# A change to a kernel

A Trainium2 kernel in raw Bass for eight cores. Each change is traced through the code before it is run; then its result is given, and at the end why.

## The inputs

From the reference program:

~~~python
kernel_name = 'mk_sandwich_d1_jaxref_1024_83c07e'
def setup_inputs(seed: int = 0):
    np.random.seed(seed)
    _w = jnp.asarray
    def _L0_attn_setup():
        import jax, jax.numpy as jnp
        import numpy as np
        D_MODEL = 1024
        NUM_HEADS = 16
        WINDOW = 128
        DISP = WINDOW // 2
        SHIFTED = True
        NEG = -9000000000000000.0
        def _create_mask(w):
            m = np.ones((w, w), dtype=np.float32)
            m[:DISP, -DISP:] = 0.0
            m[-DISP:, :DISP] = 0.0
            return jnp.asarray(m)
        key = jax.random.key(seed)
        ks = jax.random.split(key, 5)
        b, s, d = (4, 8192, D_MODEL)
        sc = 1.0 / np.sqrt(d)
        return {'x': jax.random.normal(ks[0], (b, s, d), jnp.float32), 'w_qkv': jax.random.normal(ks[1], (d, 3 * d), jnp.float32) * sc, 'b_qkv': jax.random.normal(ks[2], (3 * d,), jnp.float32) * 0.02, 'w_o': jax.random.normal(ks[3], (d, d), jnp.float32) * sc, 'b_o': jax.random.normal(ks[4], (d,), jnp.float32) * 0.02}
    _L0_attn_in = _L0_attn_setup()
    def _L0_ffn_setup():
        import jax, jax.numpy as jnp
        import numpy as np
        B, S, D = (2, 2048, 1024)
        I = 512
        E = 16
        TOP_K = 2
        def _mlp(x, wg, wu, wd):
            return jnp.einsum('bsi,id->bsd', jax.nn.silu(x @ wg) * (x @ wu), wd)
        key = jax.random.key(seed)
        ks = jax.random.split(key, 10)
        sc_d = 1.0 / np.sqrt(D)
        sc_i = 1.0 / np.sqrt(I)
        return {'x': jax.random.normal(ks[0], (B, S, D), dtype=jnp.float32), 'gate_w': jax.random.normal(ks[1], (D, E), dtype=jnp.float32) * sc_d, 'gate_b': jnp.zeros((E,), dtype=jnp.float32), 'shared_wg': jax.random.normal(ks[2], (D, I), dtype=jnp.float32) * sc_d, 'shared_wu': jax.random.normal(ks[3], (D, I), dtype=jnp.float32) * sc_d, 'shared_wd': jax.random.normal(ks[4], (I, D), dtype=jnp.float32) * sc_i, 'experts_wg': jax.random.normal(ks[5], (E, D, I), dtype=jnp.float32) * sc_d, 'experts_wu': jax.random.normal(ks[6], (E, D, I), dtype=jnp.float32) * sc_d, 'experts_wd': jax.random.normal(ks[7], (E, I, D), dtype=jnp.float32) * sc_i}
    _L0_ffn_in = _L0_ffn_setup()
    _d = {
        "L0_attn_x": _L0_attn_in["x"],
        "L0_attn_w_qkv": _L0_attn_in["w_qkv"],
        "L0_attn_b_qkv": _L0_attn_in["b_qkv"],
        "L0_attn_w_o": _L0_attn_in["w_o"],
        "L0_attn_b_o": _L0_attn_in["b_o"],
        "L0_ffn_gate_w": _L0_ffn_in["gate_w"],
        "L0_ffn_gate_b": _L0_ffn_in["gate_b"],
        "L0_ffn_shared_wg": _L0_ffn_in["shared_wg"],
        "L0_ffn_shared_wu": _L0_ffn_in["shared_wu"],
        "L0_ffn_shared_wd": _L0_ffn_in["shared_wd"],
        "L0_ffn_experts_wg": _L0_ffn_in["experts_wg"],
        "L0_ffn_experts_wu": _L0_ffn_in["experts_wu"],
        "L0_ffn_experts_wd": _L0_ffn_in["experts_wd"],
    }
    _x0 = _d["L0_attn_x"]
    _d["L0_attn_x"] = jax.random.normal(jax.random.fold_in(jax.random.key(seed), 1), (8, 4096, 1024), dtype=_x0.dtype)
    del _x0
    return _d
~~~

## The kernel

This version passes the check below. Parts that the changes do not touch are left out, as marked.

~~~python
from contextlib import ExitStack
import numpy as np
import concourse.bass as bass
import concourse.mybir as mybir
F32 = mybir.dt.float32
HALF = mybir.dt.float16
I32 = mybir.dt.int32
U8 = mybir.dt.uint8
NPHALF = np.float16
AF = mybir.ActivationFunctionType
ALU = mybir.AluOpType
AX = mybir.AxisListType
D = 1024
NE = 16
DI = 512
NQ = 2
ST = 128 * NQ
NSEG = 2 * NQ
NSLOT = 4
NCH = 24
NX = 7
GB = 4
C_REV, C_THR, C_LOW = 0, 16, 48
NCF = 304
NJ = 80
NOH = 6
OB = 4
WBLOCKS = (0, 2, 1, 3, 4, 5)
NWST = 4
SH_SLOT = (NE + 1) % NSLOT
NYB = 5
NXB = 6
NOB = 3
def build(ntok):
    nc = bass.Bass("TRN2", target_bir_lowering=False)
    NT = ntok // 128
    NG = NT // NQ
    NTILE = 2 * NT + NE - 1
    NSTEP = NTILE - NSLOT + 1
    NSB = 16
    EARLY = [0, 2, 0, 4, 0, 6] + [4 * (gi % 2) for gi in range(6, NSB)]
    NSH = NT
    xh = nc.dram_tensor("x", [ntok, D], F32, kind="ExternalInput")
    wqkv = nc.dram_tensor("wqkv", [6, 128, 8, 512], F32, kind="ExternalInput")
    wo = nc.dram_tensor("wo", [128, 8, D], F32, kind="ExternalInput")
    gatew = nc.dram_tensor("gatew", [D, NE], F32, kind="ExternalInput")
    swg = nc.dram_tensor("swg", [128, 8 * DI], F32, kind="ExternalInput")
    swu = nc.dram_tensor("swu", [128, 8 * DI], F32, kind="ExternalInput")
    swd = nc.dram_tensor("swd", [128, 4 * D], F32, kind="ExternalInput")
    ewg = nc.dram_tensor("ewg", [NE, 128, 8 * DI], F32, kind="ExternalInput")
    ewu = nc.dram_tensor("ewu", [NE, 128, 8 * DI], F32, kind="ExternalInput")
    ewd = nc.dram_tensor("ewd", [NE, 128, 4 * D], F32, kind="ExternalInput")
    bqk = nc.dram_tensor("bqk", [128, 16], F32, kind="ExternalInput")
    bvcol = nc.dram_tensor("bvcol", [128, 8], F32, kind="ExternalInput")
    borow = nc.dram_tensor("borow", [1, D], F32, kind="ExternalInput")
    gbrow = nc.dram_tensor("gbrow", [1, NE], F32, kind="ExternalInput")
    consth = nc.dram_tensor("consth", [128, 512 + ntok // 128], HALF, kind="ExternalInput")
    constf = nc.dram_tensor("constf", [128, NCF], F32, kind="ExternalInput")
    outh = nc.dram_tensor("out", [ntok, D], F32, kind="ExternalOutput")
    x2h = nc.dram_tensor("x2h", [ntok, D], F32)
    z2h = nc.dram_tensor("z2h", [ntok, D], HALF)
    yh = nc.dram_tensor("yh", [NTILE * 128, D], F32)
    scr = nc.dram_tensor("scr", [NE + 1, 128, NCH * 512], HALF)
    ctx = ExitStack()
    ctx_a = ExitStack()
    ctx_b = ExitStack()
    ctx_r = ExitStack()
    def sb(name, shape, dt, stack=ctx):
        return stack.enter_context(nc.sbuf_tensor(name, shape, dt))
    def sem(name):
        return ctx.enter_context(nc.semaphore(name))
# ... lines 72 to 85 left out
    t_flag = sb("t_flag", [128, NJ], I32)
    bnst = sb("bnst", [128, 2, 6], F32)
    mv = sb("mv", [128, 2, 2], F32)
    mva = sb("mva", [128, 6, 2], F32)
    ngm = sb("ngm", [128, 6], F32)
    rsa = sb("rsa", [128, 4], F32)
    nma = sb("nma", [128, 4], F32)
    epsc = sb("epsc", [128, 1], F32)
    st4 = sb("st4", [128, 6], F32)
    nm4, rstd4, nmr4 = st4[:, 0:2], st4[:, 2:4], st4[:, 4:6]
    ids = cst[:, 0:128]
    ustr = cst[:, 128:256]
    ones = cst[:, 256:384]
    iota = cst[:, 384:512]
    val = cst[:, 512:512 + NT]
    wqkv_sb = sb("wqkv_sb", [128, 8, 3 * D], HALF, ctx_a)
    wo_sb = sb("wo_sb", [128, 8, D], HALF, ctx_a)
    xr = sb("xr", [128, NX, D], F32, ctx_a)
    z1_tm = sb("z1_tm", [128, 2, D], HALF, ctx_a)
    z1_fm = sb("z1_fm", [128, 8, ST], HALF, ctx_a)
    qf = sb("qf", [128, 8, ST], HALF, ctx_a)
    kf = sb("kf", [128, 8, ST], HALF, ctx_a)
    vt = sb("vt", [128, NQ, D], HALF, ctx_a)
    of = sb("of", [128, 8, ST], HALF, ctx_a)
    ctx_f = ExitStack()
    bobf = sb("bobf", [128, D], F32, ctx_f)
    ctx_f.close()
    z2_tm = sb("z2_tm", [128, 2, D], HALF, ctx_a)
    sm = sb("sm", [128, 2, 512], F32, ctx_a)
    psb = sb("psb", [128, 2, 512], HALF, ctx_a)
    pts = sb("pts", [128, 2, 512], HALF, ctx_a)
    bvm = sb("bvm", [128, 8, 128], HALF, ctx_a)
    bobs = sb("bobs", [128, D], HALF, ctx_a)
    esel = sb("esel", [128, 128], HALF, ctx_a)
    gatew_sb = sb("gatew_sb", [128, 8, NE], HALF, ctx_a)
    bqk_sb = sb("bqk_sb", [128, 16], F32, ctx_a)
    bqk8 = sb("bqk8", [128, 8], F32, ctx_a)
    bvc = sb("bvc", [128, 8], F32, ctx_a)
    mx = sb("mx", [128, 2, 8], F32, ctx_a)
    ssum = sb("ssum", [128, 8], F32, ctx_a)
    rr = sb("rr", [128, 8], F32, ctx_a)
    glr = sb("glr", [128, 2, GB * NQ, NE], F32, ctx_a)
    gl = sb("gl", [128, GB * NQ, NE], F32, ctx_a)
    ge = sb("ge", [128, GB * NQ, NE], F32, ctx_a)
    m1 = sb("m1", [128, GB * NQ], F32, ctx_a)
    m2 = sb("m2", [128, GB * NQ], F32, ctx_a)
    mi = sb("mi", [128, GB * NQ], F32, ctx_a)
    den = sb("den", [128, GB * NQ], F32, ctx_a)
    cnt = sb("cnt", [128, NT, NE], HALF, ctx_a)
    cum = sb("cum", [128, NT + 1, NE], HALF, ctx_a)
    z2_room = ExitStack()
    z2_fm = sb("z2_fm", [128, NT // 4, 8, 512], HALF, z2_room)
    z2_room.close()
    wst = sb("wst", [128, NWST, 8, 512], F32, ctx_a)
    ctx_a.close()
    wslot = sb("wslot", [128, NSLOT, NCH * 1024], U8, ctx_b)
    hss = sb("hss", [128, 4, 4, 512], HALF, ctx_b)
# ... lines 143 to 148 left out
    ysb = sb("ysb", [128, 3, D], F32, ctx_b)
    ctx_b.close()
    sb("route_room", [128, NSLOT, NCH * 1024], U8, ctx_r)
    sb("route_room2", [128, 16384], U8, ctx_r)
    ctx_o = ExitStack()
    sb("zt_room", [128, 4, D], HALF, ctx_o)
    big = sb("big", [128, NJ * NE], F32, ctx_o)
    ctx_o.close()
    oh_row = sb("oh_row", [128, NOH, OB, 128], HALF, ctx_r)
    oh_val = sb("oh_val", [128, NOH, OB, NJ], HALF, ctx_r)
# ... lines 159 to 180 left out
    psa = ctx.enter_context(nc.psum_tensor("PSA", [128, 8, 512], F32))
    PS = psa.ap()
    PSH = psa.ap().bitcast(HALF)
    s_cst = sem("s_cst")
    s_bias = sem("s_bias")
# ... lines 186 to 231 left out
    s_z1 = sem("s_z1")
    s_z1fm = sem("s_z1fm")
    s_vev = sem("s_vev")
    s_t2 = sem("s_t2")
    s_gl = sem("s_gl")
    s_z2 = sem("s_z2")
# ... lines 238 to 244 left out
    s_bvm = sem("s_bvm")
    s_bob = sem("s_bob")
    s_sub = sem("s_sub")
    s_p = sem("s_p")
# ... lines 249 to 262 left out
    s_eps = sem("s_eps")
    s_sel = sem("s_sel")
    s_wcd = sem("s_wcd")
    s_wca = sem("s_wca")
    def kpf(s):
        return s.rearrange("(k p) f -> p k f", p=128)
    def flat(t):
        return t.rearrange("p a b -> p (a b)")
    def rows(dram, t, n):
        return dram[128 * t:128 * (t + n), :].rearrange("(q p) d -> p q d", p=128)
    def n_of(j, ring):
        return j // ring + 1
    def prog_gpsimd(gp):
        gp.memset(epsc[:, :], 1e-5).then_inc(s_eps, 1)
        for r in range(NWST):
            gp.wait_ge(s_wst[r], 16 * n_of(5 - (5 - r) % NWST, NWST))
        gp.dma_start(out=wo_sb[:, :, :], in_=wo[:, :, :]).then_inc(s_wo_ld, 16)
        gp.dma_start(out=gatew_sb[:, :, :], in_=kpf(gatew)).then_inc(s_gw, 16)
        gp.memset(bobs[:, :], 0.0)
        gp.memset(esel[:, :], 0.0)
        gp.drain()
        gp.memset(esel[0:1, :], 1.0)
        gp.memset(esel[32:33, :], 1.0).then_inc(s_sel, 1)
        def convert(e, lo, src):
            return gp.dma_start(out=scr[e][:, lo:lo + 4096].rearrange("p (a f) -> p a f", f=2048),
                                in_=src.rearrange("p (a f) -> p a f", f=2048))
        convert(NE, 0, swg[:, :]).then_inc(s_cvs, 16)
        convert(NE, 4096, swu[:, :]).then_inc(s_cvs, 16)
        convert(NE, 8192, swd[:, :]).then_inc(s_cvs, 16)
        for e in range(NE):
            s_conv = s_conv0 if e < NSLOT else s_conv1
            if e == NE - 2:
                gp.wait_ge(s_shw, 16)
            elif e == NE - 1:
                gp.wait_ge(s_w0[0], 16)
            elif e >= 1:
                gp.wait_ge(s_x2, NQ * e)
            convert(e, 0, ewg[e]).then_inc(s_conv, 16)
            convert(e, 4096, ewu[e]).then_inc(s_conv, 16)
            convert(e, 8192, ewd[e]).then_inc(s_conv, 16)
        for r in range(2):
            gp.wait_ge(s_z2st[r], 16 * (NT // 2))
        gp.wait_ge(s_idx, 1)
        for j in range(NTILE):
            if j >= 4:
                gp.wait_ge(s_zt, j - 3)
            gp.indirect_dma_start(
                out=zt[:, j % 4, :], out_offset=None, in_=z2h[:, :],
                in_offset=bass.IndirectOffsetOnAxis(ap=idx[:, j:j + 1], axis=0)).then_inc(s_zg[j % 4], 16)
        for r in range(3):
            gp.wait_ge(s_yst[r], 16 * n_of(NTILE - 1 - (NTILE - 1 - r) % 3, 3))
        def fetch(t):
            gp.indirect_dma_start(
                out=y1b[:, t % NYB, :], out_offset=None, in_=yh[:, :],
                in_offset=bass.IndirectOffsetOnAxis(ap=posi[:, 0, t:t + 1], axis=0)).then_inc(s_y1[t % NYB], 16)
            gp.indirect_dma_start(
                out=y2b[:, t % NYB, :], out_offset=None, in_=yh[:, :],
                in_offset=bass.IndirectOffsetOnAxis(ap=posi[:, 1, t:t + 1], axis=0)).then_inc(s_y2[t % NYB], 16)
        for t in range(NYB):
            fetch(t)
        for t in range(NT):
            if t + NYB < NT:
                gp.wait_ge(s_fa, t + 1)
                fetch(t + NYB)
            gp.wait_ge(s_o, t + 1)
            gp.wait_ge(s_x2l[t % NXB], 16 * n_of(t, NXB))
            gp.tensor_tensor(out=ob[:, t % NOB, :], in0=ob[:, t % NOB, :], in1=x2b[:, t % NXB, :],
                             op=ALU.add).then_inc(s_fin, 1)
    def prog_sync(sp):
        def load_x(t):
            sp.dma_start(out=xr[:, t % NX, :], in_=xh[128 * t:128 * (t + 1), :]
                         ).then_inc(s_x[t % NX], 16)
        def load_w(b):
            if b >= NWST:
                sp.wait_ge(s_wcd, b - NWST + 1)
                sp.wait_ge(s_wca, b - NWST + 1)
            sp.dma_start(out=wst[:, b % NWST, :, :], in_=wqkv[WBLOCKS[b]]
                         ).then_inc(s_wst[b % NWST], 16)
        load_x(0)
        load_x(1)
        sp.dma_start(out=cst[:, :], in_=consth[:, :]).then_inc(s_cst, 16)
        sp.dma_start(out=bqk_sb[:, :], in_=bqk[:, :]).then_inc(s_cst, 16)
        for b in range(4):
            load_w(b)
        load_x(2)
        load_x(3)
        load_w(4)
        load_w(5)
        sp.dma_start(out=cf[:, :], in_=constf[:, :]).then_inc(s_bias, 16)
        sp.dma_start(out=gbb[:, :], in_=gbrow.ap().broadcast_to([128, NE])).then_inc(s_bias, 16)
        sp.dma_start(out=bvc[:, :], in_=bvcol[:, :]).then_inc(s_bias, 16)
        sp.dma_start(out=bobf[0:1, :], in_=borow[:, :]).then_inc(s_bias, 16)
        sp.dma_start(out=bobf[32:33, :], in_=borow[:, :]).then_inc(s_bias, 16)
        for t in range(4, NX):
            load_x(t)
        for t in range(NT):
            if t == NT - 2 * NQ:
                sp.wait_ge(s_cvs, 48)
                sp.wait_ge(s_v, 4 * NG)
                sp.dma_start(out=wslot[:, 0, 0:16384].bitcast(HALF), in_=scr[NE][:, 0:8192]
                             ).then_inc(s_shw, 16)
            if t == NT - NQ:
                sp.wait_ge(s_conv0, 16 * 3 * NSLOT)
                sp.dma_start(out=wslot[:, 1, :].bitcast(HALF), in_=scr[0]).then_inc(s_w0[0], 16)
            sp.wait_ge(s_x2, t + 1)
            sp.dma_start(out=x2h[128 * t:128 * (t + 1), :], in_=xr[:, t % NX, :]
                         ).then_inc(s_x2st[t % 4], 16)
            sp.wait_ge(s_z2, t + 1)
            sp.dma_start(out=z2h[128 * t:128 * (t + 1), :], in_=z2_tm[:, t % 2, :]
                         ).then_inc(s_z2st[t % 2], 16)
            if t + NX < NT:
# ... lines 374 to 378 left out
        sp.dma_start(out=wslot[:, 2, :].bitcast(HALF), in_=scr[1]).then_inc(s_w0[1], 16)
        sp.dma_start(out=wslot[:, 3, :].bitcast(HALF), in_=scr[2]).then_inc(s_w0[2], 16)
        sp.dma_start(out=wslot[:, 0, 16384:24576].bitcast(HALF), in_=scr[3][:, 8192:12288]
                     ).then_inc(s_w3d, 16)
        sp.wait_ge(s_su, NSB)
        sp.dma_start(out=wslot[:, 0, 0:16384].bitcast(HALF), in_=scr[3][:, 0:8192]
                     ).then_inc(s_w0[3], 16)
# ... lines 386 to 415 left out
        def load_x2(t):
            sp.dma_start(out=x2b[:, t % NXB, :], in_=x2h[128 * t:128 * (t + 1), :]
                         ).then_inc(s_x2l[t % NXB], 16)
# ... lines 419 to 428 left out
    def prog_tensor(pe):
        def mm8(out, lhs, rhs):
            last = None
            for kc in range(8):
                last = pe.matmul(out, lhs(kc), rhs(kc), start=(kc == 0), stop=(kc == 7))
            return last
        def z1_tr(g, q):
# ... lines 436 to 442 left out
            elif q == 0 and g == 1:
                pe.wait_ge(s_z1fm, 2)
            else:
                pe.wait_ge(s_z1fm, t)
            for c in range(8):
                last = pe.transpose(PSH[:, 4, 128 * c:128 * c + 128],
                                    z1_tm[:, t % 2, 128 * c:128 * c + 128], ids)
            last.then_inc(s_tr1, 1)
        def qk(g, c):
            if c == 0:
                pe.wait_ge(s_z1fm, NQ * (g + 1))
            if c >= 2:
                pe.wait_ge(s_qkev, 16 * g + 2 * c - 2)
            elif g >= 1:
                pe.wait_ge(s_vev, 4 * (g - 1) + 3 + c)
            for which in range(2):
                off = 1024 * which + 128 * c
                last = mm8(PS[:, c % 2, ST * which:ST * which + ST],
                           lambda kc: wqkv_sb[:, kc, off:off + 128], lambda kc: z1_fm[:, kc, :])
            last.then_inc(s_qk, 1)
        def v_half(g, vi):
            half, q = vi // 2, vi % 2
            if vi < 2:
                pe.wait_ge(s_qkev, 16 * g + 14 + 2 * vi)
            else:
                pe.wait_ge(s_vev, 4 * g + vi - 1)
            mm8(PS[:, vi % 2, :], lambda kc: z1_fm[:, kc, 128 * q:128 * q + 128],
                lambda kc: wqkv_sb[:, kc, 2048 + 512 * half:2048 + 512 * half + 512]
                ).then_inc(s_v, 1)
# ... lines 472 to 488 left out
        def p_tr(g, p):
            pe.wait_ge(s_p, 4 * g + p + 1)
            if p == 0:
                if g + 1 < NG:
                    pe.wait_ge(s_z1fm, NQ * (g + 2))
                else:
                    pe.wait_ge(s_yfm, NQ * (g - 1))
# ... lines 496 to 504 left out
        def pv(g, p, parity):
# ... lines 506 to 513 left out
            for ci in range(2):
                c = 2 * p + ci
                for s in range(parity, NSEG, 2):
                    tq = s // 2
                    for hp in range(2):
                        last = pe.matmul(
                            PS[64 * hp:64 * hp + 64, 5, ST * ci + 64 * s:ST * ci + 64 * s + 64],
                            vt[64 * parity:64 * parity + 64, tq,
                               128 * c + 64 * hp:128 * c + 64 * hp + 64],
                            pts[64 * parity:64 * parity + 64, p % 2,
                                ST * ci + 128 * tq + 64 * hp:ST * ci + 128 * tq + 64 * hp + 64],
                            start=True, stop=True, tile_position=(64 * parity, 64 * hp))
            last.then_inc(s_pva if parity == 0 else s_pv, 1)
        def out_proj(t, jh):
            g, q = t // NQ, t % NQ
            bank = 6 if t + 1 < NT else 2
            if jh == 0:
                pe.wait_ge(s_of, 4 * (g + 1))
                if t == 0:
                    pe.wait_ge(s_bob, 1)
                elif t + 1 < NT:
                    pe.wait_ge(s_x2, t)
                else:
                    pe.wait_ge(s_sh, 2)
                if q == 0 and g >= 1:
                    pe.wait_ge(s_gl, g)
            pe.matmul(PS[:, bank + jh, :], esel[:, :], bobs[:, 512 * jh:512 * jh + 512],
                      start=True, stop=False)
            for c in range(8):
                last = pe.matmul(PS[:, bank + jh, :], of[:, c, 128 * q:128 * q + 128],
                                 wo_sb[:, c, 512 * jh:512 * jh + 512], start=False,
                                 stop=(c == 7))
            if jh == 1:
                last.then_inc(s_wo, 1)
        def z2_tr(t):
            pe.wait_ge(s_z2, t + 1)
            g, q = t // NQ, t % NQ
            bank = 4 if t + NQ < NT else 7
            if g + 1 < NG:
                pe.wait_ge(s_ptev, 4 * (g + 1) + 3 + q)
            elif q == 0:
                pe.wait_ge(s_x2, t + 1)
            else:
                pe.wait_ge(s_yfm, t)
            for c in range(8):
                last = pe.transpose(PSH[:, bank, 128 * c:128 * c + 128],
                                    z2_tm[:, t % 2, 128 * c:128 * c + 128], ids)
            last.then_inc(s_tr2, 1)
        def gate(g):
            pe.wait_ge(s_yfm, NQ * (g + 1))
            pe.wait_ge(s_x2, NQ * (g + 1))
            if g == 0:
                pe.wait_ge(s_gw, 16)
            for q in range(NQ):
                t = NQ * g + q
                last = mm8(PS[:, 6, NE * q:NE * q + NE],
                           lambda kc: z2_fm[:, t // 4, kc, 128 * (t % 4):128 * (t % 4) + 128],
                           lambda kc: gatew_sb[:, kc, :])
            last.then_inc(s_gate, 1)
        z1_tr(0, 0)
        z1_tr(0, 1)
        def have_w(n):
            pe.wait_ge(s_wcd, n)
            pe.wait_ge(s_wca, n)
# ... lines 578 to 588 left out
        v_half(0, 3)
        def shared_up(gi, slot, bank, halves=(0, 1)):
            sg, i = gi // 4, gi % 4
            for which in halves:
                base = 8192 * which + 256 * i
                last = mm8(PS[:, bank + which, :],
                           lambda k: wslot[:, slot, base + 1024 * k:base + 1024 * k + 256].bitcast(HALF),
                           lambda k: z2_fm[:, sg, k, :])
            if 1 in halves:
                last.then_inc(s_su, 1)
        def shared_early(gi, halves=(0, 1)):
            if gi == 0:
                pe.wait_ge(s_vev, 4 * NG)
                pe.wait_ge(s_shw, 16)
            elif EARLY[gi] in EARLY[:gi]:
                pe.wait_ge(s_sh, gi - EARLY[gi - 1::-1].index(EARLY[gi]))
            elif EARLY[gi] == 2:
                pe.wait_ge(s_sub, 4 * NG)
            elif EARLY[gi] == 4:
                pe.wait_ge(s_of, 4 * NG)
                pe.wait_ge(s_yfm, NT - NQ)
            else:
                pe.wait_ge(s_gl, NG)
                pe.wait_ge(s_yfm, NT)
            shared_up(gi, 0, EARLY[gi], halves)
# ... lines 614 to 708 left out
        shared_early(5)
        pe.wait_ge(s_cnt, NG // GB + 1)
        pe.matmul(PS[:, 2, :], ustr, flat(cnt[:, :, :]), start=True, stop=False)
        pe.matmul(PS[:, 2, :], ones, flat(cum[:, 0:NT, :]), start=False, stop=True)
        pe.matmul(PS[:, 3, 0:NE], ones, cum[:, NT, :], start=True, stop=True).then_inc(s_rank, 1)
        def token_of_row(n):
            pe.wait_ge(s_oh, n + 1)
            for q in range(OB):
                t = (OB * n + q) % NT
                lhs = oh_row[:, n % NOH, q, :]
                last = pe.matmul(PS[:, 6, 0:NJ], lhs, oh_val[:, n % NOH, q, :],
                                 start=(OB * n + q == 0), stop=(OB * n + q == 2 * NT - 1))
                if t >= 16:
                    last = pe.matmul(PS[:, 7, 0:NJ], lhs, oh_til[:, n % NOH, q, :],
                                     start=(OB * n + q == 16), stop=(OB * n + q == 2 * NT - 1))
            last.then_inc(s_ix, 1)
# ... lines 725 to 733 left out
        def z_tr(j):
            pe.wait_ge(s_zg[j % 4], 16 * n_of(j, 4))
            if j >= 1:
                pe.wait_ge(s_zfm, j)
            else:
                pe.wait_ge(s_sh, NSB)
            for c in range(8):
                last = pe.transpose(PSH[:, 0, 128 * c:128 * c + 128],
                                    zt[:, j % 4, 128 * c:128 * c + 128], ids)
            last.then_inc(s_zt, 1)
        def weights_of(j):
            pe.reg_load(r_slot, t_slot[0:1, j:j + 1])
            return pe.snap(r_slot, min_val=0, max_val=NSLOT - 1)
        def chunk(v_slot, i):
            ch = wslot[:, bass.ds(v_slot, 1), 1024 * i:1024 * (i + 1)]
            return ch.rearrange("p a f -> p (a f)").bitcast(HALF)
        def address_of(mm):
            return bass.RegisterHandle(mm.ins.ins[0].regref, pe.engine)
# ... lines 752 to 769 left out
        def up_second(j, v_slot):
            for k in range(4, 8):
                for which in range(2):
                    mm = pe.matmul(PS[:, 2 + 2 * (j % 2) + which, :],
                                   zfm[:, j % 2, 128 * k:128 * k + 128],
                                   chunk(v_slot, 8 * which + k), start=False, stop=(k == 7))
                    pe.free_register(address_of(mm))
            mm.then_inc(s_up, 1)
        def h_tr(j):
            pe.wait_ge(s_h, j + 1)
            if j >= 1:
                pe.wait_ge(s_hfm, j)
            for i in range(4):
                last = pe.transpose(PSH[:, 1, 128 * i:128 * i + 128],
                                    hb[:, j % 2, 128 * i:128 * i + 128], ids)
            last.then_inc(s_ht, 1)
# ... lines 786 to 803 left out
        def forget(v_slot, first):
            n = int(first.name.split("_")[-1])
            pe.free_register(bass.RegisterHandle(f"PE_tmp_{n - 2}", pe.engine))
            pe.free_register(v_slot.val)
# ... lines 808 to 830 left out
        def shared_down(t):
            if t >= 2:
                pe.wait_ge(s_fa, t - 1)
            pe.wait_ge(s_sh, 4 * (t // 4 + 1))
            for half in range(2):
                for i in range(4):
                    ch = 1024 * (16 + 2 * i + half)
                    last = pe.matmul(PS[:, 4 + 2 * (t % 2) + half, :],
                                     hss[:, t // 4 % 4, i, 128 * (t % 4):128 * (t % 4) + 128],
                                     wslot[:, SH_SLOT, ch:ch + 1024].bitcast(HALF),
                                     start=(i == 0), stop=(i == 3))
            last.then_inc(s_sd, 1)
# ... lines 843 to 849 left out
    def prog_scalar(act):
        def norm(stage, t, rs, nm, src, dst):
            k = 2 * stage + t % 2
            act.wait_ge(s_var[stage], t + 1)
            act.activation(out=rs, in_=mva[:, k, 1:2], func=AF.Ln, bias=epsc[:, 0:1], scale=1.0)
            act.drain()
            act.activation(out=rs, in_=rs, func=AF.Exp, scale=-0.5)
            act.drain()
            act.activation(out=nm, in_=ngm[:, k:k + 1], func=AF.Identity, bias=0.0, scale=rs)
            act.drain()
            return act.activation(out=dst, in_=src, func=AF.Identity, bias=nm, scale=rs)
        def ln1(t):
            if t >= 2:
                act.wait_ge(s_tr1, t - 1)
            norm(0, t, rsa[:, t % 2:t % 2 + 1], nma[:, t % 2:t % 2 + 1],
                 xr[:, t % NX, :], z1_tm[:, t % 2, :]).then_inc(s_z1, 1)
        def ln2(t):
            bank = 6 if t + 1 < NT else 2
            ps = PS[:, bank:bank + 2, :].rearrange("p a b -> p (a b)")
            norm(1, t, rsa[:, 2 + t % 2:3 + t % 2], nma[:, 2 + t % 2:3 + t % 2], ps, ps
                 ).then_inc(s_t2, 1)
        def ln3(t):
            if t >= 2:
                act.wait_ge(s_z2st[t % 2], 16 * (t // 2))
                act.wait_ge(s_tr2, t - 1)
            norm(2, t, rstd3[:, t:t + 1], nmr3[:, t:t + 1], xr[:, t % NX, :], z2_tm[:, t % 2, :]
                 ).then_inc(s_z2, 1)
        def copy(out, src):
            return act.activation(out=out, in_=src, func=AF.Identity, bias=0.0, scale=1.0)
        def z1_evac(t):
            act.wait_ge(s_tr1, t + 1)
            if t % 2 == 0 and t >= 2:
                act.wait_ge(s_v, 2 * t)
            copy(z1_fm[:, :, 128 * (t % 2):128 * (t % 2) + 128],
                 PSH[:, 4, :].rearrange("p (a c) -> p a c", c=128)).then_inc(s_z1fm, 1)
        def z2_evac(t):
            act.wait_ge(s_tr2, t + 1)
            copy(z2_fm[:, t // 4, :, 128 * (t % 4):128 * (t % 4) + 128],
                 PSH[:, 4 if t + NQ < NT else 7, :].rearrange("p (a c) -> p a c", c=128)).then_inc(s_yfm, 1)
        def qk_evac(g, c):
            act.wait_ge(s_qk, 8 * g + c + 1)
            if g >= 1:
                act.wait_ge(s_s, 4 * (g - 1) + c // 2 + 1)
            act.activation(out=qf[:, c, :], in_=PS[:, c % 2, 0:ST], func=AF.Identity,
                           bias=bqk8[:, c:c + 1], scale=0.125).then_inc(s_qkev, 1)
            act.activation(out=kf[:, c, :], in_=PS[:, c % 2, ST:2 * ST], func=AF.Identity,
                           bias=bqk_sb[:, 8 + c:9 + c], scale=1.0).then_inc(s_qkev, 1)
        def v_evac(g, vi):
            act.wait_ge(s_v, 4 * g + vi + 1)
            if g >= 1:
                act.wait_ge(s_pv, 4 * g)
            copy(vt[:, vi % 2, 512 * (vi // 2):512 * (vi // 2) + 512], PS[:, vi % 2, :]
                 ).then_inc(s_vev, 1)
        def exps(g, p):
            act.wait_ge(s_sub, 4 * g + p + 1)
            if 4 * g + p >= 2:
                act.wait_ge(s_pt, 4 * g + p - 1)
            act.activation(out=psb[:, p % 2, :], in_=sm[:, p % 2, :],
                           func=AF.Exp).then_inc(s_exp, 1)
        def o_evac(g, p):
            act.wait_ge(s_pv, 4 * g + p + 1)
            if g >= 1:
                act.wait_ge(s_wo, NQ * g)
            copy(of[:, 2 * p:2 * p + 2, :], PS[:, 5, :].rearrange("p (a c) -> p a c", c=ST)
                 ).then_inc(s_of, 1)
        def logits(g):
            n = g // GB
            q0 = NQ * (g % GB)
            act.wait_ge(s_gate, g + 1)
            if n >= 2:
                act.wait_ge(s_glb, n - 1)
            copy(glr[:, n % 2, q0:q0 + NQ, :],
                 PS[:, 6, 0:NQ * NE].rearrange("p (q e) -> p q e", e=NE)).then_inc(s_gl, 1)
        def gate_exp(n, q0=0, q1=GB * NQ):
            act.wait_ge(s_glb, n + 1)
            act.activation(out=ge[:, q0:q1, :], in_=gl[:, q0:q1, :], func=AF.Exp,
                           scale=-1.0).then_inc(s_ge, 1)
        def shared_silu(gi, bank):
            act.wait_ge(s_su, gi + 1)
            if gi >= NSB:
                act.wait_ge(s_sd, 4 * ((gi - NSB) // 4 + 1))
            act.activation(out=hss[:, gi // 4 % 4, gi % 4, :], in_=PS[:, bank, :],
                           func=AF.Silu).then_inc(s_sgs, 1)
        def cast_w(b):
            o = 512 * WBLOCKS[b]
            act.wait_ge(s_wst[b % NWST], 16 * n_of(b, NWST))
            copy(wqkv_sb[:, 4:8, o:o + 512], wst[:, b % NWST, 4:8, :]).then_inc(s_wca, 1)
# ... lines 937 to 1040 left out
        def row_values(n):
            t, r = OB * n % NT, n % NOH
            act.wait_ge(s_oht, n + 1)
            if n >= NOH:
                act.wait_ge(s_ix, n - NOH + 1)
            for q in range(OB):
                last = act.activation(out=oh_val[:, r, q, :], in_=oh_til[:, r, q, :],
                                      func=AF.Identity, bias=0.0, scale=valf[:, t + q:t + q + 1])
            last.then_inc(s_oh, 1)
# ... lines 1050 to 1055 left out
        def silu(j):
            act.wait_ge(s_up, j + 1)
            if j >= 2:
                act.wait_ge(s_h, j - 1)
            act.activation(out=gs[:, j % 2, :], in_=PS[:, 2 + 2 * (j % 2), :],
                           func=AF.Silu).then_inc(s_gs, 1)
# ... lines 1062 to 1074 left out
        def norm3(t):
            act.wait_ge(s_x2l[t % NXB], 16 * n_of(t, NXB))
            if t == 0:
                act.wait_ge(s_dn, NTILE)
            if t >= NOB:
                act.wait_ge(s_o, t - NOB + 1)
            act.activation(out=acc[:, t % NOB, :], in_=x2b[:, t % NXB, :], func=AF.Identity,
                           bias=nmr3[:, t:t + 1], scale=rstd3[:, t:t + 1]).then_inc(s_z2f, 1)
# ... lines 1083 to 1097 left out
        for t in range(NT):
            if t + 1 < NT:
                norm3(t + 1)
            norm4(t)
            if t % 2 == 0 and 4 <= t < 20:
                shared_silu(NSB + t - 4, 0)
                shared_silu(NSB + t - 3, 2)
    def prog_vector(v):
        def stats(dst, src):
            v.drain()
            v.bn_stats(bnst[:, 0, :], src[:, 0:512])
            v.bn_stats(bnst[:, 1, :], src[:, 512:1024])
            v.drain()
            return v.bn_aggr(dst, flat(bnst.ap()))
        def norm_stats(stage, t, src):
            k = 2 * stage + t % 2
            stats(mva[:, k, :], src)
            v.drain()
            v.tensor_scalar(out=ngm[:, k:k + 1], in0=mva[:, k, 0:1], scalar1=-1.0, scalar2=None,
                            op0=ALU.mult, op1=ALU.bypass).then_inc(s_var[stage], 1)
        def stats1(t):
            if t >= 2:
                v.wait_ge(s_z1, t - 1)
            v.wait_ge(s_x[t % NX], 16 * n_of(t, NX))
            norm_stats(0, t, xr[:, t % NX, :])
        def attn_of(t):
            bank = 6 if t + 1 < NT else 2
            return PS[:, bank:bank + 2, :].rearrange("p a b -> p (a b)")
        def stats2(t):
            v.wait_ge(s_wo, t + 1)
            norm_stats(1, t, attn_of(t))
        def x2_add(t):
            v.wait_ge(s_t2, t + 1)
            x = xr[:, t % NX, :]
            v.tensor_tensor(out=x, in0=attn_of(t), in1=x, op=ALU.add).then_inc(s_x2, 1)
        def stats3(t):
            if t >= 2:
                v.wait_ge(s_z2, t - 1)
            norm_stats(2, t, xr[:, t % NX, :])
        def sub_max(g, p):
            sc = PS[:, 2 + p % 2, :].rearrange("p (s t) -> p s t", t=64)
            v.wait_ge(s_s, 4 * g + p + 1)
            v.tensor_reduce(mx[:, p % 2, :], sc, axis=AX.X, op=ALU.max)
            v.drain()
            if 4 * g + p >= 2:
                v.wait_ge(s_exp, 4 * g + p - 1)
            v.tensor_tensor(out=sm[:, p % 2, :].rearrange("p (s t) -> p s t", t=64), in0=sc,
                            in1=mx[:, p % 2, :].unsqueeze(2).broadcast_to([128, 8, 64]),
                            op=ALU.subtract).then_inc(s_sub, 1)
        def normalise(g, p):
            pr = psb[:, p % 2, :].rearrange("p (s t) -> p s t", t=64)
            v.wait_ge(s_exp, 4 * g + p + 1)
            v.drain()
            v.tensor_reduce(ssum[:, :], pr, axis=AX.X, op=ALU.add)
            v.drain()
            v.reciprocal(rr[:, :], ssum[:, :])
            v.drain()
            v.tensor_tensor(out=pr, in0=pr, in1=rr[:, :].unsqueeze(2).broadcast_to([128, 8, 64]),
                            op=ALU.mult).then_inc(s_p, 1)
        def pt_evac(g, p):
            v.wait_ge(s_pt, 4 * g + p + 1)
            if 4 * g + p >= 2:
                v.wait_ge(s_pv, 4 * g + p - 1)
            v.tensor_copy(pts[:, p % 2, :], PSH[:, 4, 0:512]).then_inc(s_ptev, 1)
        nt = GB * NQ
        PARTS = [(n, n, 0, nt) for n in range(NG // GB - 1)]
        PARTS += [(NG // GB - 1, NG // GB - 1, 0, nt - NQ), (NG // GB, NG // GB - 1, nt - NQ, nt)]
        def over_q(col):
            return col.unsqueeze(2).broadcast_to([128, col.shape[1], NE])
        def first_best(dst, m, q0, q1):
            rev = cf[:, C_REV:C_REV + NE].unsqueeze(1).broadcast_to([128, q1 - q0, NE])
            l, e = gl[:, q0:q1, :], ge[:, q0:q1, :]
            v.tensor_reduce(m[:, q0:q1], l, axis=AX.X, op=ALU.max)
# ... lines 1171 to 1179 left out
        def gating_bias(part):
            k, n, q0, q1 = PARTS[part]
            v.wait_ge(s_gl, GB * n + q1 // NQ)
            v.drain()
            v.tensor_tensor(out=gl[:, q0:q1, :], in0=glr[:, n % 2, q0:q1, :],
                            in1=gbb[:, :].unsqueeze(1).broadcast_to([128, q1 - q0, NE]),
                            op=ALU.add).then_inc(s_glb, 1)
        def gating_first(part):
            k, n, q0, q1 = PARTS[part]
            o1 = oh1[:, nt * n + q0:nt * n + q1, :]
            l, e = gl[:, q0:q1, :], ge[:, q0:q1, :]
            v.wait_ge(s_ge, k + 1)
            v.tensor_scalar(out=e, in0=e, scalar1=1.0, scalar2=None, op0=ALU.add, op1=ALU.bypass)
            v.drain()
            v.reciprocal(l, e)
            v.drain()
            first_best(o1, m1, q0, q1)
            v.scalar_tensor_tensor(out=l, in0=o1, scalar=-2.0, in1=l, op0=ALU.mult, op1=ALU.add)
            v.drain()
        def gating_second(part):
# ... lines 1200 to 1204 left out
            first_best(o2, m2, q0, q1)
            v.tensor_tensor(out=d, in0=m1[:, q0:q1], in1=m2[:, q0:q1], op=ALU.add)
            v.drain()
            v.reciprocal(d, d)
            v.drain()
            v.tensor_tensor(out=gw1[:, t0:t1], in0=m1[:, q0:q1], in1=d, op=ALU.mult)
            v.tensor_tensor(out=gw2[:, t0:t1], in0=m2[:, q0:q1], in1=d, op=ALU.mult)
            v.tensor_tensor(out=cnt[:, t0:t1, :], in0=o1, in1=o2, op=ALU.add)
            v.drain()
        def gating_count(part):
            k, n, q0, q1 = PARTS[part]
            for t in range(nt * n + q0, nt * n + q1):
                last = v.tensor_tensor(out=cum[:, t + 1, :], in0=cum[:, t, :], in1=cnt[:, t, :],
                                       op=ALU.add)
                v.drain()
            last.then_inc(s_cnt, 1)
        def shared_gate_up(gi, bank):
            h = hss[:, gi // 4 % 4, gi % 4, :]
            v.wait_ge(s_sgs, gi + 1)
            v.tensor_tensor(out=h, in0=h, in1=PS[:, bank, :], op=ALU.mult).then_inc(s_sh, 1)
        def shared_early(gi):
            shared_gate_up(gi, EARLY[gi] + 1)
        def cast_w(b):
            o = 512 * WBLOCKS[b]
            v.wait_ge(s_wst[b % NWST], 16 * n_of(b, NWST))
            v.tensor_copy(wqkv_sb[:, 0:4, o:o + 512], wst[:, b % NWST, 0:4, :]).then_inc(s_wcd, 1)
        stats1(0)
        stats1(1)
        cast_w(0)
        cast_w(1)
        v.wait_ge(s_cst, 32)
        v.tensor_scalar(out=bqk8[:, :], in0=bqk_sb[:, 0:8], scalar1=0.125, scalar2=None,
                        op0=ALU.mult, op1=ALU.bypass).then_inc(s_bq8, 1)
        v.memset(cum[:, 0, :], 0.0)
        cast_w(2)
        cast_w(3)
        stats1(2)
        stats1(3)
        cast_w(4)
        cast_w(5)
        v.wait_ge(s_bias, 80)
        v.tensor_copy(bvm[:, :, :], bvc[:, :].unsqueeze(2).broadcast_to([128, 8, 128])
                      ).then_inc(s_bvm, 1)
        for i in range(NG):
            now, prv = i < NG, i >= 1
            a = NQ * (i - 1)
            if now:
                sub_max(i, 0)
                normalise(i, 0)
            if prv:
                stats2(a)
            if now:
                pt_evac(i, 0)
                sub_max(i, 1)
            if prv:
                x2_add(a)
            if now:
                normalise(i, 1)
                sub_max(i, 2)
# ... lines 1264 to 1270 left out
            if now:
                pt_evac(i, 2)
                sub_max(i, 3)
            if prv:
                x2_add(a + 1)
            if now:
                normalise(i, 3)
            if i + 1 == NG:
                shared_early(0)
            if prv:
                stats3(a + 1)
            if now:
                pt_evac(i, 3)
            if i + 2 < NG:
                stats1(a + 6)
                stats1(a + 7)
            if i == 0:
                v.wait_ge(s_bmm, 1)
                for r in (0, 32):
                    v.tensor_tensor(out=bobf[r:r + 1, :], in0=bobf[r:r + 1, :],
                                    in1=PS[r:r + 1, 6:8, :].rearrange("p a b -> p (a b)"),
                                    op=ALU.add)
                v.drain()
                v.wait_ge(s_sel, 1)
                v.tensor_copy(bobs[0:1, :], bobf[0:1, :])
                v.tensor_copy(bobs[32:33, :], bobf[32:33, :])
                v.drain()
                v.tensor_tensor(out=bobs[32:33, :], in0=bobf[32:33, :], in1=bobs[32:33, :],
                                op=ALU.subtract).then_inc(s_bob, 1)
            n = (i - 1) // GB - 1
            if n >= 0:
                if i % GB == 1:
                    gating_bias(n)
                elif i % GB == 2:
                    gating_first(n)
                elif i % GB == 3:
                    gating_second(n)
                else:
                    gating_count(n)
        p0, p1 = NG // GB - 1, NG // GB
        shared_early(1)
        gating_bias(p0)
        gating_first(p0)
        stats2(NT - 2)
        stats2(NT - 1)
        x2_add(NT - 2)
# ... lines 1317 to 1329 left out
        v.wait_ge(s_rank, 1)
        thr = cf[:, C_THR:C_THR + 32].unsqueeze(1).broadcast_to([128, NE, 32])
        low = cf[:, C_LOW:C_LOW + NE * NE].rearrange("p (a b) -> p a b", b=NE)
        jj = iota[:, 0:NJ].unsqueeze(2).broadcast_to([128, NJ, NE])
        b32 = big[:, 0:NE * 32].rearrange("p (a b) -> p a b", b=32)
        b16 = big[:, 0:NE * NE].rearrange("p (a b) -> p a b", b=NE)
        bj = big[:, :].rearrange("p (a b) -> p a b", b=NE)
        bt = big[:, 0:NT * NE].rearrange("p (a b) -> p a b", b=NE)
        v.tensor_tensor(out=b32, in0=PS[:, 3, 0:NE].unsqueeze(2).broadcast_to([128, NE, 32]),
                        in1=thr, op=ALU.is_gt)
        v.drain()
        v.tensor_reduce(ntl[:, :], b32, axis=AX.X, op=ALU.add)
        v.drain()
        v.tensor_tensor(out=b16, in0=ntl[:, :].unsqueeze(1).broadcast_to([128, NE, NE]), in1=low,
                        op=ALU.mult)
        v.drain()
        v.tensor_reduce(stt_e[:, :], b16, axis=AX.X, op=ALU.add)
        v.drain()
        v.tensor_tensor(out=end_e[:, :], in0=stt_e[:, :], in1=ntl[:, :], op=ALU.add)
# ... lines 1349 to 1372 left out
        def one_hot(n):
            k, t, r = OB * n // NT, OB * n % NT, n % NOH
            if n >= NOH:
                v.wait_ge(s_ix, n - NOH + 1)
            v.tensor_tensor(out=oh_til[:, r, :, :],
                            in0=iota[:, 0:NJ].unsqueeze(1).broadcast_to([128, OB, NJ]),
                            in1=til_f[:, k, t:t + OB].unsqueeze(2).broadcast_to([128, OB, NJ]),
                            op=ALU.is_equal)
            v.tensor_tensor(out=oh_row[:, r, :, :],
                            in0=iota.unsqueeze(1).broadcast_to([128, OB, 128]),
                            in1=row_f[:, k, t:t + OB].unsqueeze(2).broadcast_to([128, OB, 128]),
                            op=ALU.is_equal).then_inc(s_oht, 1)
# ... lines 1385 to 1395 left out
        v.tensor_tensor(out=idx[:, :], in0=PS[:, 6, 0:NJ], in1=ixf[:, :],
                        op=ALU.add).then_inc(s_idx, 1)
        shared_early(13)
        v.drain()
# ... lines 1400 to 1423 left out
        def z_evac(j):
            v.wait_ge(s_zt, j + 1)
            if j >= 2:
                v.wait_ge(s_up, j - 1)
            v.tensor_copy(zfm[:, j % 2, :], PSH[:, 0, 0:D]).then_inc(s_zfm, 1)
        def gate_up(j):
            v.wait_ge(s_gs, j + 1)
            if j >= 2:
                v.wait_ge(s_ht, j - 1)
            v.tensor_tensor(out=hb[:, j % 2, :], in0=gs[:, j % 2, :],
                            in1=PS[:, 3 + 2 * (j % 2), :], op=ALU.mult).then_inc(s_h, 1)
        def h_evac(j):
            v.wait_ge(s_ht, j + 1)
            if j >= 2:
                v.wait_ge(s_dn, j - 1)
            v.tensor_copy(hfm[:, j % 2, :], PSH[:, 1, 0:DI]).then_inc(s_hfm, 1)
        def y_evac(j):
            v.wait_ge(s_dn0, j + 1)
            if j >= 3:
                v.wait_ge(s_yst[j % 3], 16 * n_of(j - 3, 3))
            v.tensor_copy(ysb[:, j % 3, 0:512], PS[:, 6, :]).then_inc(s_yd, 1)
# ... lines 1445 to 1454 left out
        for t in range(NT):
# ... lines 1456 to 1466 left out
            b = 4 + 2 * (t % 2)
            v.tensor_tensor(out=a, in0=flat(PS[:, b:b + 2, :]), in1=a, op=ALU.add).then_inc(s_fa, 1)
            if t >= 2:
                v.wait_ge(s_o, t - 1)
# ... lines 1471 to 1499 left out
def _rows(w):
    w = np.asarray(w, np.float32)
    a, f = w.shape[-2:]
    w = w.reshape(w.shape[:-2] + (a // 128, 128, f))
    return np.ascontiguousarray(np.swapaxes(w, -3, -2))
# ... lines 1505 to 1527 left out
        borow=np.asarray(b_o, np.float32).reshape(1, D),
# ... lines 1529 to 1536 left out
    B, S, Dm = x.shape
# ... lines 1538 to 1555 left out
~~~

## The check

Each version is built for the chip and then run in the instruction-level simulator with its race detector on. The run must end, and the outputs must be finite and agree with the reference within bounds. A version can fail by a data race, a semaphore race, a deadlock, NaN or inf, wrong values, a read of memory that it has not written, or a refusal by the build. The simulator fills memory that was never written with NaN and refuses most reads of bytes that still belong to an earlier tile. The race detector takes semaphore waits and drains, with what follows from them, as order. Queue order serves between TensorE's matmuls and transposes, except in the row-tile case below; on another engine it does not order a compute instruction's write after an earlier compute instruction's read, whatever the distance. It also counts as data races, when nothing orders them, two engines on one PSUM bank and 32-partition quadrant, reads included; two matmuls from different row tiles of one tiling mode into one bank and quadrant; and two Pool instructions in which different Q7 cores both read or both write the same 16 partitions, the cores being counted from each operand's start partition. A wait on an engine's compute instruction covers its earlier compute instructions. Most reads of SBUF or PSUM bytes last written under another tensor's name are refused, padding included.

## Change 1, to the kernel above

~~~diff
--- before.py
+++ after.py
@@ -37,6 +37,7 @@
     NG = NT // NQ
     NTILE = 2 * NT + NE - 1
     NSTEP = NTILE - NSLOT + 1
+    NVB = NT - 2
     NSB = 16
     EARLY = [0, 2, 0, 4, 0, 6] + [4 * (gi % 2) for gi in range(6, NSB)]
     NSH = NT
@@ -101,6 +102,9 @@
     wqkv_sb = sb("wqkv_sb", [128, 8, 3 * D], HALF, ctx_a)
     wo_sb = sb("wo_sb", [128, 8, D], HALF, ctx_a)
     xr = sb("xr", [128, NX, D], F32, ctx_a)
+    ctx_f = ExitStack()
+    bobs = sb("bobs", [128, D], HALF, ctx_f)
+    ctx_f.close()
     z1_tm = sb("z1_tm", [128, 2, D], HALF, ctx_a)
     z1_fm = sb("z1_fm", [128, 8, ST], HALF, ctx_a)
     qf = sb("qf", [128, 8, ST], HALF, ctx_a)
@@ -114,8 +118,10 @@
     sm = sb("sm", [128, 2, 512], F32, ctx_a)
     psb = sb("psb", [128, 2, 512], HALF, ctx_a)
     pts = sb("pts", [128, 2, 512], HALF, ctx_a)
-    bvm = sb("bvm", [128, 8, 128], HALF, ctx_a)
-    bobs = sb("bobs", [128, D], HALF, ctx_a)
+    ctx_v = ExitStack()
+    bvm = sb("bvm", [128, 8, 128], HALF, ctx_v)
+    ctx_v.close()
+    bob = sb("bob", [128, D], F32, ctx_a)
     esel = sb("esel", [128, 128], HALF, ctx_a)
     gatew_sb = sb("gatew_sb", [128, 8, NE], HALF, ctx_a)
     bqk_sb = sb("bqk_sb", [128, 16], F32, ctx_a)
@@ -278,7 +284,6 @@
             gp.wait_ge(s_wst[r], 16 * n_of(5 - (5 - r) % NWST, NWST))
         gp.dma_start(out=wo_sb[:, :, :], in_=wo[:, :, :]).then_inc(s_wo_ld, 16)
         gp.dma_start(out=gatew_sb[:, :, :], in_=kpf(gatew)).then_inc(s_gw, 16)
-        gp.memset(bobs[:, :], 0.0)
         gp.memset(esel[:, :], 0.0)
         gp.drain()
         gp.memset(esel[0:1, :], 1.0)
@@ -351,8 +356,7 @@
         sp.dma_start(out=cf[:, :], in_=constf[:, :]).then_inc(s_bias, 16)
         sp.dma_start(out=gbb[:, :], in_=gbrow.ap().broadcast_to([128, NE])).then_inc(s_bias, 16)
         sp.dma_start(out=bvc[:, :], in_=bvcol[:, :]).then_inc(s_bias, 16)
-        sp.dma_start(out=bobf[0:1, :], in_=borow[:, :]).then_inc(s_bias, 16)
-        sp.dma_start(out=bobf[32:33, :], in_=borow[:, :]).then_inc(s_bias, 16)
+        sp.dma_start(out=bobf[:, :], in_=borow.ap().broadcast_to([128, D])).then_inc(s_bias, 16)
         for t in range(4, NX):
             load_x(t)
         for t in range(NT):
@@ -537,12 +541,14 @@
                     pe.wait_ge(s_sh, 2)
                 if q == 0 and g >= 1:
                     pe.wait_ge(s_gl, g)
-            pe.matmul(PS[:, bank + jh, :], esel[:, :], bobs[:, 512 * jh:512 * jh + 512],
-                      start=True, stop=False)
+            if t >= NVB:
+                pe.wait_ge(s_bob, 2)
+                pe.matmul(PS[:, bank + jh, :], esel[:, :], bobs[:, 512 * jh:512 * jh + 512],
+                          start=True, stop=False)
             for c in range(8):
                 last = pe.matmul(PS[:, bank + jh, :], of[:, c, 128 * q:128 * q + 128],
-                                 wo_sb[:, c, 512 * jh:512 * jh + 512], start=False,
-                                 stop=(c == 7))
+                                 wo_sb[:, c, 512 * jh:512 * jh + 512],
+                                 start=(c == 0 and t < NVB), stop=(c == 7))
             if jh == 1:
                 last.then_inc(s_wo, 1)
         def z2_tr(t):
@@ -1125,6 +1131,8 @@
             return PS[:, bank:bank + 2, :].rearrange("p a b -> p (a b)")
         def stats2(t):
             v.wait_ge(s_wo, t + 1)
+            if t < NVB:
+                v.tensor_tensor(out=attn_of(t), in0=attn_of(t), in1=bob[:, :], op=ALU.add)
             norm_stats(1, t, attn_of(t))
         def x2_add(t):
             v.wait_ge(s_t2, t + 1)
@@ -1242,7 +1250,7 @@
         stats1(3)
         cast_w(4)
         cast_w(5)
-        v.wait_ge(s_bias, 80)
+        v.wait_ge(s_bias, 64)
         v.tensor_copy(bvm[:, :, :], bvc[:, :].unsqueeze(2).broadcast_to([128, 8, 128])
                       ).then_inc(s_bvm, 1)
         for i in range(NG):
@@ -1286,16 +1294,15 @@
                 stats1(a + 7)
             if i == 0:
                 v.wait_ge(s_bmm, 1)
-                for r in (0, 32):
-                    v.tensor_tensor(out=bobf[r:r + 1, :], in0=bobf[r:r + 1, :],
-                                    in1=PS[r:r + 1, 6:8, :].rearrange("p a b -> p (a b)"),
-                                    op=ALU.add)
+                v.tensor_tensor(out=bob[:, :], in0=bobf[:, :],
+                                in1=PS[:, 6:8, :].rearrange("p a b -> p (a b)"),
+                                op=ALU.add).then_inc(s_bob, 1)
+            if i == NG - 1:
+                v.wait_ge(s_sel, 1)
+                v.wait_ge(s_z1fm, NT)
+                v.tensor_copy(bobs[:, :], bob[:, :])
                 v.drain()
-                v.wait_ge(s_sel, 1)
-                v.tensor_copy(bobs[0:1, :], bobf[0:1, :])
-                v.tensor_copy(bobs[32:33, :], bobf[32:33, :])
-                v.drain()
-                v.tensor_tensor(out=bobs[32:33, :], in0=bobf[32:33, :], in1=bobs[32:33, :],
+                v.tensor_tensor(out=bobs[32:33, :], in0=bob[32:33, :], in1=bobs[32:33, :],
                                 op=ALU.subtract).then_inc(s_bob, 1)
             n = (i - 1) // GB - 1
             if n >= 0:
~~~

### Trace

1. The diff, hunk by hunk.
- `NVB = NT - 2`: new constant.
- `bobs` moves to a short-lived stack after `xr`, at the address then taken by `z1_tm`.
- `bvm` goes to a stack that closes at once; new `bob` [128, D] F32 takes that address in `ctx_a`.
- Pool: `memset(bobs)` removed.
- SP: two one-row `bobf` loads become one broadcast load; `s_bias` gets four increments.
- `out_proj`: the bias matmul and a wait `s_bob >= 2` apply only for `t >= NVB`; the first product carries `start` otherwise.
- `stats2`: in-place PSUM add of `bob` for `t < NVB`.
- `s_bias` wait drops from 80 to 64.
- `i == 0`: `bob` is made from `bobf` and banks 6, 7. `i == NG - 1`: `bobs` is made, with a second `s_bob` increment.

2. Sizes. 32768 tokens over eight cores give ntok 4096, so NT = 32, NG = 16, NVB = 30. That fits `cum`'s flat 512 columns in bank 2. Old `bvm` + `bobs` took 2048 + 2048 bytes; `bob` takes 4096. Everything from `esel` onwards keeps its address, `z2_fm` and `wst` included. No growth.

3. Offsets within `ctx_a`: `wqkv_sb` 49152, `wo_sb` 16384, `xr` 28672, so `bobs` is at 94208..96256 and `z1_tm` at 94208..98304. `bobs` therefore shares bytes with `z1_tm[:, 0, :]`. `of` ends at 118784; `z2_tm`/`bobf` run to 122880; `sm`, `psb`, `pts` to 131072; `bvm`/`bob` start at 131072 and `bob` ends at 135168.

4. Does `bobs` overwrite a live `z1_tm`? The only writes to `bobs` are in DVE iteration 15, after `v.wait_ge(s_z1fm, NT)`. `z1_evac(t)` increments `s_z1fm` after waiting `s_tr1 >= t + 1`, so 32 means all 32 transposes have read `z1_tm`, and each followed its `ln1` write. No `ln1(32)` exists. The old early memset of `bobs` is gone, so nothing touches those bytes as `bobs` before.

5. Is all of `bobs` written under its name before the bias matmul reads 128 rows? `v.tensor_copy(bobs[:, :], bob[:, :])` writes every row, then a drain, then row 32 becomes `bob` minus its fp16 value. `esel` is zero except rows 0 and 32, so the other rows contribute finite times zero. The sum is hi plus lo, as before. `bobs[32:33]` as both input and output is one instruction in place, and both SBUF inputs start in quadrant 1.

6. Does a later tensor overwrite `bobs` too early? `wslot` spans 4 × 24576 = 98304 bytes from the same base, so slot 3 (73728..98304) covers it. The DMA into slot 3 comes after the SP loop, whose last trip waits `s_x2 >= 32`. `x2_add(31)` needs `s_t2`, then `s_var`, then `s_wo >= 32`, so both late bias matmul pairs have finished. The slots loaded early are 0 and 1, below 49152. `hss` starts at 98304, beyond `bobs`.

7. `bob` over `bvm`. DVE writes `bvm` and increments `s_bvm`; the product of `bvm` and `wo_sb` is in left-out PE lines. `v.wait_ge(s_bmm, 1)` precedes the write of `bob`, as it preceded the use of the result. An unprinted later read of `bvm` cannot be excluded, but the name `s_bmm` and the buffer's role leave one use. `bvm` is 128 columns wide, so its product fills 128 rows of banks 6 and 7; the printed lines show rows 0 and 32 being used.

8. Could a routing buffer land on `bob` while it is still live? Its last reads are in DVE iteration 15. The printed `ctx_r` and `ctx_b` buffers there are written by the routing and expert phases, after `s_rank` or `s_idx`. Bytes 133120..135168 formerly held `bobs`, live even longer; 131072..133120 are newly live late. Some allocations are left out, which leaves a little doubt and no shown conflict.

9. `bobf`. `borow.ap().broadcast_to([128, D])` has the form used for `gbb`. The increments are `cf`, `gbb`, `bvc`, `bobf`: 4 × 16 = 64, matching the wait; the broadcast is the last of the four and the full total is needed. `bobf` fills `z2_tm`'s 4096 bytes. The first `z2_tm` write, `ln3(0)`, waits `s_var[2] >= 1`, which DVE increments in iteration 1 after reading `bobf` in iteration 0.

10. Banks 6 and 7 at `i == 0`: the read now covers four quadrants. `out_proj(0)` waits `s_bob >= 1`, attached to that very read. PE, as their next writer, is held back.

11. `stats2(t)`, new add. Operands: output PSUM F32, `in0` PSUM, `in1` SBUF; one PSUM tensor input, which the Trainium skill allows for VectorE, and a 4-byte write. Trip t = 0 in iteration 1: `bob` was written in iteration 0, and `sub_max(1, 0)` and `normalise(1, 0)` both drain between. Trip t = 15: `s_wo >= 16` first, then the add, then `stats` opens with `v.drain()` before `bn_stats` reads PSUM. Trip t = 29: still bank 6, added in iteration 15. t = 30 and 31 skip it.

12. Who else uses those banks meanwhile? `ln2` waits `s_var[1]`, incremented after the add. `out_proj(t + 1)` waits `s_x2 >= t + 1`. `gate(g)` waits `s_x2 >= NQ * (g + 1)`, and the next group's `out_proj` waits `s_gl >= g + 1`. The window from `s_wo` to `s_x2` belongs to DVE and ACT alone, and those alternate by semaphore. Write-after-read against `x2_add(t - 1)` goes through `s_x2`, PE and `s_wo`.

13. Accumulation flags. For t < 30, c = 0 has `start=True` per bank, c = 7 stops. For t = 30, 31 the bias matmul starts and c = 0 continues. Each `jh` has its own bank, so neither clears the other's bits.

14. Does the wait `s_bob >= 2` form a cycle? It is met at the end of DVE iteration 15. Before it DVE waits on `s_sel` and `s_z1fm >= 32`, the latter already needed by `qk(15, 0)`. `out_proj(30)` needs `s_of >= 64`, hence `pv(15, 3)`, hence `pt_evac(15, 3)`, which DVE issues before the `bobs` block. After that evacuation DVE needs no PE work to reach the increment. `out_proj(29)` and below never wait for 2. No cycle.

15. Lost waits. The `s_sel` wait moved to iteration 15. Only `out_proj` for t >= 30 reads `esel` now, and it follows `s_bob >= 2`, which follows `s_sel`. Both `s_bob` increments come from DVE instructions in order, so the waits for 1 and 2 are unambiguous. Should a left-out line still wait `s_bias >= 80` it would hang; none is visible.

16. Weighing. No fault follows from the printed lines. The riskiest new access is `bobs` over `z1_tm[:, 0, :]`, closed by `v.wait_ge(s_z1fm, NT)` before it and by SP's `s_x2` wait ahead of the slot 3 load. The forecast is a pass, with residual doubt over left-out routing allocations and waits.

Verdict before the run: it passes the check (chance of passing: 85 in 100).

### Result

The version passed the check.

## Why change 1 passed

A near version failed with a data race:

~~~text
RaceCondition: Single-core race (core 0)
READ(bobf) without proper synchronization with prior op WRITE(z2_tm) which is Activation instruction #102, but this READ is only synchronized with Activation instructions through #98.
Prior Instruction I-21392 : ACT Activation out=[dt.float16@z2_tm_set:[[2048, 128], [1, 1024]]] in=[dt.float32@xr_set:[[7168, 128], [1, 1024]], dt.float32@nmr3_set:[[32, 128], [1, 1]], dt.float32@rstd3_set:[[32, 128], [1, 1]], 0] func=ActivationFunctionType.Identity  update:S[s_z2]++1
[cut]
~~~

From that version to this one:

~~~diff
--- before.py
+++ after.py
@@ -103,4 +103,7 @@
     wo_sb = sb("wo_sb", [128, 8, D], HALF, ctx_a)
     xr = sb("xr", [128, NX, D], F32, ctx_a)
+    ctx_f = ExitStack()
+    bobs = sb("bobs", [128, D], HALF, ctx_f)
+    ctx_f.close()
     z1_tm = sb("z1_tm", [128, 2, D], HALF, ctx_a)
     z1_fm = sb("z1_fm", [128, 8, ST], HALF, ctx_a)
@@ -116,6 +119,8 @@
     psb = sb("psb", [128, 2, 512], HALF, ctx_a)
     pts = sb("pts", [128, 2, 512], HALF, ctx_a)
-    bvm = sb("bvm", [128, 8, 128], HALF, ctx_a)
-    bobs = sb("bobs", [128, D], HALF, ctx_a)
+    ctx_v = ExitStack()
+    bvm = sb("bvm", [128, 8, 128], HALF, ctx_v)
+    ctx_v.close()
+    bob = sb("bob", [128, D], F32, ctx_a)
     esel = sb("esel", [128, 128], HALF, ctx_a)
     gatew_sb = sb("gatew_sb", [128, 8, NE], HALF, ctx_a)
@@ -280,5 +285,4 @@
         gp.dma_start(out=wo_sb[:, :, :], in_=wo[:, :, :]).then_inc(s_wo_ld, 16)
         gp.dma_start(out=gatew_sb[:, :, :], in_=kpf(gatew)).then_inc(s_gw, 16)
-        gp.memset(bobs[:, :], 0.0)
         gp.memset(esel[:, :], 0.0)
         gp.drain()
@@ -1129,5 +1133,5 @@
             v.wait_ge(s_wo, t + 1)
             if t < NVB:
-                v.tensor_tensor(out=attn_of(t), in0=attn_of(t), in1=bobf[:, :], op=ALU.add)
+                v.tensor_tensor(out=attn_of(t), in0=attn_of(t), in1=bob[:, :], op=ALU.add)
             norm_stats(1, t, attn_of(t))
         def x2_add(t):
@@ -1291,13 +1295,13 @@
             if i == 0:
                 v.wait_ge(s_bmm, 1)
-                v.tensor_tensor(out=bobf[:, :], in0=bobf[:, :],
+                v.tensor_tensor(out=bob[:, :], in0=bobf[:, :],
                                 in1=PS[:, 6:8, :].rearrange("p a b -> p (a b)"),
                                 op=ALU.add).then_inc(s_bob, 1)
-            if i == 1:
+            if i == NG - 1:
                 v.wait_ge(s_sel, 1)
-                v.tensor_copy(bobs[0:1, :], bobf[0:1, :])
-                v.tensor_copy(bobs[32:33, :], bobf[32:33, :])
+                v.wait_ge(s_z1fm, NT)
+                v.tensor_copy(bobs[:, :], bob[:, :])
                 v.drain()
-                v.tensor_tensor(out=bobs[32:33, :], in0=bobf[32:33, :], in1=bobs[32:33, :],
+                v.tensor_tensor(out=bobs[32:33, :], in0=bob[32:33, :], in1=bobs[32:33, :],
                                 op=ALU.subtract).then_inc(s_bob, 1)
             n = (i - 1) // GB - 1
~~~

The riskiest point is where the biases live once `stats2` needs one every trip. `bobf` is allocated in `ctx_f`, which closes just before `z2_tm`, so the two share 4096 bytes. In the near version `stats2` read `in1=bobf[:, :]` on every trip below NVB, while `ln3` writes `z2_tm` from ACT. Its message names that pair: READ(bobf) against WRITE(z2_tm), an ACT Activation with `update:S[s_z2]++1`. The message does not name the reader; the `stats2` add is the likely one, though that version's `bobs` copies at `i == 1` read `bobf` too.

Here `stats2` reads `in1=bob[:, :]`, and `bob` has its own place in `ctx_a`, over the closed `bvm`. `bobf` is read once, at `i == 0`, by the instruction that makes `bob`. `ln3(0)` waits for `s_var[2]`, which DVE first increments in iteration 1, so the last `bobf` read precedes the first `z2_tm` write.

The fp16 `bobs`, moved over `z1_tm`, is kept right by `v.wait_ge(s_z1fm, NT)`, which stands after all 32 z1 transposes. The rule, a read ordered against the other name's writes, comes from the message and the check.

On a chip. No chip run of this version is shown, and a pass in the simulator leaves that open.

The trace in hindsight. The forecast was right. Steps 7 and 9 decided it: `bob` has its own bytes over `bvm`, and `bobf` has its only read before the first `z2_tm` write. Step 4 closed the second overlay. Recounted: `bobs` 2048 bytes inside `z1_tm`'s 4096; `bob` 4096 equals old `bvm` plus `bobs`; `s_bias` 4 × 16 = 64; NVB = 30. Steps 7, 8 and 15 rested on left-out lines: other `bvm` readers, unprinted routing buffers and a stray `s_bias` wait. The pass settles those three for the simulator. Step 16 named `bobs` over `z1_tm` as riskiest, while the near run failed at `bobf` over `z2_tm`, which step 9 had closed.

To carry over. When a buffer that shares bytes with a later tensor gains a reader in a loop, check its last read against the first write under the other name. If the reads go on past that write, the value needs bytes of its own.
